# A change to a kernel

A Trainium2 kernel in Tile for eight cores. Each change is traced through the code before it is run; then its result is given, and at the end why.

## The inputs

From the reference program:

~~~python
kernel_name = 'mk_macaron_d2_jaxref_r8_aea6db'
~~~

The reference program's inputs, by name, type and shape, before any split over the cores:

~~~text
L0_attn_x: bfloat16 [8, 512, 128]
L0_attn_Wq: bfloat16 [128, 128]
L0_attn_bq: bfloat16 [128]
L0_attn_Wk: bfloat16 [128, 128]
L0_attn_bk: bfloat16 [128]
L0_attn_Wv: bfloat16 [128, 128]
L0_attn_bv: bfloat16 [128]
L0_attn_Wl: bfloat16 [128, 128]
L0_attn_bl: bfloat16 [128]
L0_attn_Wo: bfloat16 [128, 128]
L0_attn_bo: bfloat16 [128]
L0_ffn_w_router: bfloat16 [128, 8]
L0_ffn_w1: bfloat16 [8, 128, 512]
L0_ffn_b1: bfloat16 [8, 512]
L0_ffn_w2: bfloat16 [8, 512, 128]
L0_ffn_b2: bfloat16 [8, 128]
L1_attn_W_in: bfloat16 [128, 512]
L1_attn_W_conv: bfloat16 [256, 1, 3]
L1_attn_W_xproj: bfloat16 [256, 96]
L1_attn_W_dt: bfloat16 [64, 256]
L1_attn_b_dt: bfloat16 [256]
L1_attn_W_out: bfloat16 [256, 128]
L1_attn_ln_g: bfloat16 [256]
L1_attn_ln_b: bfloat16 [256]
L1_ffn_router_w: bfloat16 [128, 16]
L1_ffn_gate_w: bfloat16 [16, 128, 64]
L1_ffn_up_w: bfloat16 [16, 128, 64]
L1_ffn_down_w: bfloat16 [16, 64, 128]
L1_ffn_shared_gate_w: bfloat16 [128, 128]
L1_ffn_shared_up_w: bfloat16 [128, 128]
L1_ffn_shared_down_w: bfloat16 [128, 128]
~~~

## The kernel

This version passes the check below.

~~~python
import concourse.bass as bass
from concourse import mybir
from concourse.masks import make_identity
AF = mybir.ActivationFunctionType
ALU = mybir.AluOpType
AX = mybir.AxisListType
f32 = mybir.dt.float32
bf = mybir.dt.bfloat16
i32 = mybir.dt.int32
f32r = mybir.dt.float32r
T = 512
E = 128
def input_shard_spec():
    return {"L0_attn_x": (("core_a", "core_b", "hbm"), None, None)}
class K:
    def __init__(self, tc, ins, outs):
        self.tc, self.nc, self.ins, self.outs = tc, tc.nc, ins, outs
    def load(self):
        nc, ins, w = self.nc, self.ins, self.wp
        self.x_in = []
        for h in range(2):
            t = w.tile([128, 2, E], bf, name=f"x_in{h}")
            nc.sync.dma_start(out=t[:], in_=ins["L0_attn_x"][0, h * 256:(h + 1) * 256].rearrange("(p u) e -> p u e", u=2))
            self.x_in.append(t)
        self.b1r = w.tile([1, 8, 512], bf, name="b1r")
        nc.scalar.dma_start(out=self.b1r[:], in_=ins["L0_ffn_b1"].rearrange("(o i) h -> o i h", o=1))
        self.wr0 = w.tile([128, 8], bf, name="wr0")
        nc.scalar.dma_start(out=self.wr0[:], in_=ins["L0_ffn_w_router"][:, :])
        self.b2 = w.tile([8, 128], bf, name="b2")
        nc.scalar.dma_start(out=self.b2[:], in_=ins["L0_ffn_b2"][:, :])
        self.w1, self.w2 = [], []
        for q in range(4):
            a = w.tile([128, 2, 512], bf, name=f"w1_{q}")
            nc.sync.dma_start(out=a[:], in_=ins["L0_ffn_w1"][2 * q:2 * q + 2].rearrange("i p h -> p i h"))
            b = w.tile([128, 2, 4, 128], bf, name=f"w2_{q}")
            nc.sync.dma_start(out=b[:], in_=ins["L0_ffn_w2"][2 * q:2 * q + 2].rearrange("i (c p) e -> p i c e", p=128))
            for j in range(2):
                self.w1.append(a[:, j, :])
                self.w2.append(b[:, j])
    def load_rest(self):
        nc, ins, w = self.nc, self.ins, self.wp
        aw = self.aw = {}
        for n in ("Wq", "Wk", "Wv", "Wl", "Wo"):
            aw[n] = w.tile([128, 128], bf, name=n)
            nc.gpsimd.dma_start(out=aw[n][:], in_=ins["L0_attn_" + n][:, :])
        brow = self.brow = w.tile([1, 5, 128], bf, name="brow")
        for j, n in enumerate(("bq", "bk", "bv", "bl", "bo")):
            nc.sync.dma_start(out=brow[:, j, :], in_=ins["L0_attn_" + n].rearrange("(o e) -> o e", o=1))
        self.wr1 = w.tile([128, 16], bf, name="wr1")
        nc.gpsimd.dma_start(out=self.wr1[:], in_=ins["L1_ffn_router_w"][:, :])
        self.gw = w.tile([128, 18, 64], bf, name="gw")
        self.uw = w.tile([128, 18, 64], bf, name="uw")
        self.dw = w.tile([128, 9, 128], bf, name="dw")
        nc.sync.dma_start(out=self.gw[:, 0:16, :], in_=ins["L1_ffn_gate_w"].rearrange("i h f -> h i f"))
        nc.sync.dma_start(out=self.gw[:, 16:18, :], in_=ins["L1_ffn_shared_gate_w"].rearrange("h (i f) -> h i f", f=64))
        nc.sync.dma_start(out=self.uw[:, 0:16, :], in_=ins["L1_ffn_up_w"].rearrange("i h f -> h i f"))
        nc.sync.dma_start(out=self.uw[:, 16:18, :], in_=ins["L1_ffn_shared_up_w"].rearrange("h (i f) -> h i f", f=64))
        nc.sync.dma_start(out=self.dw[:, 0:8, :], in_=ins["L1_ffn_down_w"].rearrange("(q i) f h -> (i f) q h", i=2))
        nc.sync.dma_start(out=self.dw[:, 8, :], in_=ins["L1_ffn_shared_down_w"][:, :])
        self.win = w.tile([128, 512], bf, name="win")
        nc.sync.dma_start(out=self.win[:], in_=ins["L1_attn_W_in"][:, :])
        self.wcv = w.tile([128, 256, 3], bf, name="wcv")
        nc.sync.dma_start(out=self.wcv[:], in_=ins["L1_attn_W_conv"].rearrange("(o d) i k -> o d (i k)", o=1).broadcast_to([128, 256, 3]))
        self.wxp = w.tile([128, 2, 96], bf, name="wxp")
        nc.sync.dma_start(out=self.wxp[:], in_=ins["L1_attn_W_xproj"].rearrange("(c p) j -> p c j", p=128))
        self.wdt = w.tile([64, 256], bf, name="wdt")
        nc.sync.dma_start(out=self.wdt[:], in_=ins["L1_attn_W_dt"][:, :])
        vrow = self.vrow = w.tile([6, 128], bf, name="vrow")
        for j, n in enumerate(("b_dt", "ln_g", "ln_b")):
            nc.sync.dma_start(out=vrow[2 * j:2 * j + 2, :], in_=ins["L1_attn_" + n].rearrange("(c p) -> c p", p=128))
        self.wout = w.tile([128, 2, 128], bf, name="wout")
        nc.sync.dma_start(out=self.wout[:], in_=ins["L1_attn_W_out"].rearrange("(c p) e -> p c e", p=128))
    def consts(self):
        nc, w = self.nc, self.wp
        self.idf = w.tile([128, 128], f32, name="idf")
        make_identity(nc, self.idf[:])
        self.idb = w.tile([128, 128], bf, name="idb")
        nc.vector.tensor_copy(self.idb[:], self.idf[:])
        self.ones = w.tile([128, 128], bf, name="ones")
        nc.gpsimd.memset(self.ones[:], 1.0)
        self.nmean = w.tile([128, 128], bf, name="nmean")
        nc.gpsimd.memset(self.nmean[:], -1.0 / 128)
        self.pmean = w.tile([1, 128], bf, name="pmean")
        nc.gpsimd.memset(self.pmean[:], 1.0 / 128)
        self.mhalf = w.tile([128, 2], f32, name="mhalf")
        nc.vector.memset(self.mhalf[:], -0.5)
        self.epsc = w.tile([128, 1], f32, name="epsc")
        nc.vector.memset(self.epsc[:], 1e-5)
        self.wr0f = w.tile([128, 8], f32, name="wr0f")
        nc.vector.tensor_copy(self.wr0f[:], self.wr0[:])
        self.w1p = [w.tile([128, 512], bf, name=f"w1p{i}") for i in range(8)]
    def fold_b1(self, i):
        nc = self.nc
        pw = self.mid.tile([128, 512], f32, name="pw1", tag="mid")
        nc.tensor.matmul(pw[:], self.nmean[:], self.w1[i], start=True, stop=False)
        nc.tensor.matmul(pw[:], self.pmean[:], self.b1r[:, i, :], start=False, stop=True)
        nc.vector.tensor_tensor(self.w1p[i][:], pw[:], self.w1[i], ALU.add)
    def prep_attn(self):
        nc, w, aw = self.nc, self.wp, self.aw
        pt = self.mid.tile([128, 2, 128], bf, name="pt", tag="mid")
        nc.tensor.transpose(pt[:, 0, :], aw["Wk"][:], self.idb[:])
        nc.tensor.transpose(pt[:, 1, :], aw["Wv"][:], self.idb[:])
        wt = w.tile([128, 2, 128], bf, name="wkvT")
        nc.vector.tensor_copy(wt[:], pt[:])
        pw = self.mid.tile([128, 2, 128], f32, name="pw", tag="mid")
        for j in range(2):
            nc.tensor.matmul(pw[:, j, :], wt[:, j, :], aw["Wl"][:], start=True, stop=True)
        self.wkr = w.tile([128, 128], f32r, name="wkr")
        nc.vector.tensor_copy(self.wkr[:], pw[:, 0, :])
        self.wv = w.tile([128, 128], f32r, name="wvv")
        nc.vector.tensor_copy(self.wv[:], pw[:, 1, :])
        self.wor = w.tile([128, 128], f32r, name="wor")
        nc.gpsimd.tensor_copy(self.wor[:], aw["Wo"][:])
        self.wqr = w.tile([128, 128], f32r, name="wqr")
        nc.gpsimd.tensor_copy(self.wqr[:], aw["Wq"][:])
        one = self.ones[0:1, 0:1]
        pc = self.mid.tile([128, 3], f32, name="pc", tag="mid")
        for j in range(3):
            nc.tensor.matmul(pc[:, j:j + 1], self.brow[:, j, :], one, start=True, stop=True)
        bc = w.tile([128, 3], bf, name="bcol")
        nc.vector.tensor_copy(bc[:], pc[:])
        pk = self.mid.tile([128, 1], f32, name="pk", tag="mid")
        nc.tensor.matmul(pk[:], aw["Wl"][:], bc[:, 1:2], start=True, stop=False)
        nc.tensor.matmul(pk[:], self.brow[:, 3, :], one, start=False, stop=True)
        self.bqk = w.tile([128, 2], f32, name="bqk")
        nc.vector.tensor_copy(self.bqk[:, 0:1], pc[:, 0:1])
        nc.vector.tensor_copy(self.bqk[:, 1:2], pk[:])
        pv = self.mid.tile([128, 2, 128], f32, name="pv", tag="mid")
        nc.tensor.matmul(pv[:, 0, :], bc[:, 2:3].broadcast_to([128, 128]), aw["Wl"][:], start=True, stop=False)
        nc.tensor.matmul(pv[:, 0, :], self.ones[0:1, :], self.brow[:, 3, :], start=False, stop=True)
        nc.tensor.matmul(pv[:, 1, :], self.ones[0:1, :], self.brow[:, 4, :], start=True, stop=True)
        self.bvo = w.tile([128, 2, 128], f32, name="bvo")
        nc.vector.tensor_copy(self.bvo[:], pv[:])
        self.hm = w.tile([128, 4], f32, name="hm")
        nc.vector.tensor_reduce(self.hm[:], self.idf[:].rearrange("p (g i d) -> p i g d", i=4, d=8), axis=AX.XY, op=ALU.add)
    def prep_ffn1(self):
        nc, w = self.nc, self.wp
        self.wr1f = w.tile([128, 16], f32, name="wr1f")
        nc.gpsimd.tensor_copy(self.wr1f[:], self.wr1[:])
        self.sel = w.tile([16, 16, 64], bf, name="sel")
        nc.gpsimd.tensor_copy(self.sel[:], self.idf[:16, 0:16].unsqueeze(2).broadcast_to([16, 16, 64]))
    def prep_mamba(self):
        nc, w = self.nc, self.wp
        self.wc3 = w.tile([128, 3, 256], f32r, name="wc3")
        for k in range(3):
            nc.gpsimd.tensor_tensor(self.wc3[:, k, :], self.win[:, 0:256], self.wcv[:, :, k], ALU.mult)
        self.wzr = w.tile([128, 256], f32r, name="wzr")
        nc.gpsimd.tensor_copy(self.wzr[:], self.win[:, 256:512])
        self.onr = w.tile([128, 128], f32r, name="onr")
        nc.gpsimd.tensor_copy(self.onr[:], self.ones[:])
        px = self.mid.tile([64, 2, 128], bf, name="px", tag="mid")
        for c in range(2):
            nc.tensor.transpose(px[:, c, :], self.wxp[:, c, 0:64], self.idb[:])
        wxT = w.tile([64, 2, 128], bf, name="wxT")
        nc.vector.tensor_copy(wxT[:], px[:])
        pw = self.mid.tile([128, 2, 256], f32, name="pw2", tag="mid")
        for c in range(2):
            nc.tensor.matmul(pw[:, c, :], wxT[:, c, :], self.wdt[:], start=True, stop=True)
        self.wdc = w.tile([128, 2, 256], f32r, name="wdc")
        nc.vector.tensor_copy(self.wdc[:], pw[:])
        bs = w.tile([128, 2], f32, name="bs")
        nc.vector.tensor_reduce(bs[:], self.wxp[:, :, 64:80], axis=AX.X, op=ALU.add)
        cm = w.tile([128, 2], f32, name="cm")
        nc.vector.tensor_reduce(cm[:], self.wxp[:, :, 80:96], axis=AX.X, op=ALU.add)
        nc.vector.tensor_scalar(cm[:], cm[:], 1.0 / 16, None, ALU.mult)
        self.wB = w.tile([128, 2, 128], f32r, name="wB")
        self.wC = w.tile([128, 2, 8, 16], f32r, name="wC")
        for c in range(2):
            nc.vector.tensor_scalar(self.wB[:, c, :], self.ones[:], bs[:, c:c + 1], 1.0 / 256, ALU.mult, ALU.mult)
            nc.vector.tensor_scalar(self.wC[:, c], self.wxp[:, c, 80:96].unsqueeze(1).broadcast_to([128, 8, 16]), cm[:, c:c + 1], None, ALU.subtract)
        pv = self.mid.tile([128, 6], bf, name="pvr", tag="mid")
        nc.tensor.transpose(pv[:], self.vrow[:], self.idb[:6, :6])
        self.vc = w.tile([128, 6], f32, name="vc")
        nc.vector.tensor_copy(self.vc[:], pv[:])
    def ln(self, x):
        nc = self.nc
        s = self.sm
        st = s.tile([128, 2, 6], f32, name="st")
        mv = s.tile([128, 2, 2], f32, name="mv")
        for u in range(2):
            nc.vector.bn_stats(st[:, u, :], x[:, u, :])
        for u in range(2):
            nc.vector.bn_aggr(mv[:, u, :], st[:, u, :])
        v = s.tile([128, 2], f32, name="v")
        nc.vector.tensor_scalar(v[:], mv[:, :, 1], 1e-5, None, ALU.add)
        y = s.tile([128, 2], f32, name="rstd")
        nc.gpsimd.tensor_tensor(y[:], v[:], self.mhalf[:], ALU.pow)
        xn = self.act.tile([128, 2, E], f32, name="xnf")
        for u in range(2):
            nc.vector.tensor_scalar(xn[:, u, :], x[:, u, :], mv[:, u, 0:1], y[:, u:u + 1], ALU.subtract, ALU.mult)
        return xn
    def transposed(self, xn):
        pt = self.mid.tile([128, 256], f32, name="pxT", tag="mid")
        for u in range(2):
            self.nc.tensor.transpose(pt[:, u * 128:(u + 1) * 128], xn[:, u, :], self.idf[:])
        return pt
    def router(self, xTf, wr, n, half):
        nc, s = self.nc, self.sm
        pl = self.mid.tile([128, 2, n], f32, name="pl", tag="mid")
        for u in range(2):
            nc.tensor.matmul(pl[:, u, :], xTf[:, u * 128:(u + 1) * 128], wr[:], start=True, stop=True)
        m8 = s.tile([128, 2, 8], f32, name="m8")
        for u in range(2):
            nc.vector.max(m8[:, u, :], pl[:, u, :])
        d = s.tile([128, 2, n], f32, name=f"d{n}")
        nc.vector.tensor_tensor(d[:], pl[:], m8[:, :, 0:1].broadcast_to([128, 2, n]), ALU.subtract)
        mk = s.tile([128, 2, n], f32, name=f"mk{n}")
        nc.vector.tensor_tensor(mk[:], pl[:], m8[:, :, 1:2].broadcast_to([128, 2, n]), ALU.is_ge)
        yield 1
        th = s.tile([128, 2, n], f32, name=f"th{n}")
        nc.scalar.activation(th[:], d[:], AF.Tanh, scale=0.5)
        den = s.tile([128, 2, n], f32, name=f"den{n}")
        nc.vector.tensor_scalar(den[:], th[:], -1.0, 1.0, ALU.mult, ALU.add)
        rd = s.tile([128, 2, n], f32, name=f"rd{n}")
        nc.vector.reciprocal(rd[:], den[:])
        ex = s.tile([128, 2, n], f32, name=f"ex{n}")
        nc.vector.scalar_tensor_tensor(ex[:], th[:], 1.0, rd[:], ALU.add, ALU.mult)
        sm = s.tile([128, 2], f32, name="esum")
        nc.vector.tensor_reduce(sm[:], ex[:], axis=AX.X, op=ALU.add)
        nc.vector.scalar_tensor_tensor(mk[:], mk[:], half, ex[:], ALU.mult, ALU.mult)
        rs = s.tile([128, 2], f32, name="ers")
        nc.vector.reciprocal(rs[:], sm[:])
        c = s.tile([128, 2, n], f32, name=f"c{n}")
        nc.vector.tensor_tensor(c[:], mk[:], rs[:].unsqueeze(2).broadcast_to([128, 2, n]), ALU.mult)
        yield 2
        pc = self.mid.tile([n, 256], f32, name="pcT", tag="mid")
        for u in range(2):
            nc.tensor.transpose(pc[:, u * 128:(u + 1) * 128], c[:, u, :], self.idf[:])
        cT = s.tile([n, 256], bf, name=f"cT{n}")
        nc.vector.tensor_copy(cT[:], pc[:])
        yield 1
        return c, cT
    def ffn0(self, fold):
        nc = self.nc
        st = [None, None]
        def pre(h, x):
            xn = self.ln(x)
            yield 3
            pt = self.transposed(xn)
            xT = self.act.tile([128, 256], bf, name="xT1")
            nc.vector.tensor_scalar(xT[:], pt[:], 1.0, None, ALU.add)
            xTf = self.act.tile([128, 256], f32, name="xTf")
            nc.scalar.copy(xTf[:], pt[:])
            st[h] = [xT, None, None]
            yield 1
            c, cT = yield from self.router(xTf, self.wr0f, 8, 0.5)
            pb = self.mid.tile([128, 2, 128], f32, name="pb2", tag="mid")
            for u in range(2):
                nc.tensor.matmul(pb[:, u, :], cT[:, u * 128:(u + 1) * 128], self.b2[:], start=True, stop=True)
            acc = self.res.tile([128, 2, E], f32, name="acc")
            nc.vector.tensor_tensor(acc[:], pb[:], x[:], ALU.add)
            st[h] = [xT, c, acc]
        def unit(h, i):
            d = {}
            def head():
                self.need(lambda: st[h] is not None)
                xT = st[h][0]
                if fold and h == 0 and i + 2 < 8:
                    self.fold_b1(i + 2)
                d["h"] = hh = self.hp.tile([128, 4, 256], bf, name="h")
                ph = self.big.tile([128, 4, 256], f32, name="ph", tag="big")
                for ch in range(4):
                    nc.tensor.matmul(ph[:, ch, :], self.w1p[i][:, ch * 128:(ch + 1) * 128], xT[:], start=True, stop=True)
                nc.scalar.activation(hh[:], ph[:], AF.Gelu_apprx_tanh)
            def tail():
                self.need(lambda: st[h][1] is not None)
                xT, c, acc = st[h]
                hh = d["h"]
                po = self.mid.tile([128, 2, 128], f32, name="po", tag="mid")
                for u in range(2):
                    for ch in range(4):
                        nc.tensor.matmul(po[:, u, :], hh[:, ch, u * 128:(u + 1) * 128], self.w2[i][:, ch, :], start=(ch == 0), stop=(ch == 3))
                for u in range(2):
                    nc.vector.scalar_tensor_tensor(acc[:, u, :], po[:, u, :], c[:, u, i:i + 1], acc[:, u, :], ALU.mult, ALU.add)
            return head, tail
        return pre, lambda h: [unit(h, i) for i in range(8)], self.now(lambda h: st[h][2])
    def attn(self):
        nc = self.nc
        qms, kTs, vas, xbs, os = [None] * 2, [None] * 2, [None] * 2, [None] * 2, [None] * 2
        sc = 1.0 / (8.0 ** 0.5)
        def pre(h, x):
            xn = self.ln(x)
            yield 3
            pt = self.transposed(xn)
            xT = self.act.tile([128, 256], f32r, name="xTr")
            nc.vector.tensor_copy(xT[:], pt[:])
            yield 1
            pqk = self.mid.tile([128, 2, 256], f32, name="pqk", tag="mid")
            nc.tensor.matmul(pqk[:, 0, :], self.wqr[:], xT[:], start=True, stop=True)
            nc.tensor.matmul(pqk[:, 1, :], self.wkr[:], xT[:], start=True, stop=True)
            kT = self.one.tile([128, 256], f32r, name=f"kT{h}")
            nc.scalar.activation(kT[:], pqk[:, 1, :], AF.Identity, bias=self.bqk[:, 1:2])
            qm = self.one.tile([128, 4, 256], f32r, name=f"qm{h}")
            for i in range(4):
                nc.vector.tensor_scalar(qm[:, i, :], pqk[:, 0, :], self.bqk[:, 0:1], self.hm[:, i:i + 1], ALU.add, ALU.mult)
            pv = self.mid.tile([128, 2, 128], f32, name="pvv", tag="mid")
            for u in range(2):
                nc.tensor.matmul(pv[:, u, :], xT[:, u * 128:(u + 1) * 128], self.wv[:], start=True, stop=True)
            vf = self.act.tile([128, 2, 16, 8], f32, name="vf")
            nc.vector.tensor_tensor(vf[:], pv[:].rearrange("p n (h d) -> p n h d", d=8),
                                    self.bvo[:, 0:1, :].rearrange("p o (h d) -> p o h d", d=8).broadcast_to([128, 2, 16, 8]), ALU.add)
            va = self.one.tile([128, 2, 16, 17], bf, name=f"va{h}")
            nc.gpsimd.memset(va[:, :, :, 16:17], 1.0)
            nc.vector.tensor_copy(va[:, :, :, 0:8], vf[:])
            nc.gpsimd.tensor_tensor(va[:, :, :, 8:16], vf[:], va[:, :, :, 0:8], ALU.subtract)
            xb = self.res.tile([128, 2, E], f32, name="xb")
            nc.gpsimd.tensor_tensor(xb[:], x[:], self.bvo[:, 1:2, :].broadcast_to([128, 2, E]), ALU.add)
            qms[h], kTs[h], vas[h], xbs[h] = qm, kT, va, xb
        def units(qh):
            order = [(i, kh, g) for ip in (0, 2) for kh in range(2) for i in (ip, ip + 1) for g in range(2)]
            pos, started, d = {}, set(), {}
            def unit(i, kh, g):
                def head():
                    self.need(lambda: vas[kh] is not None and vas[qh] is not None)
                    ps = self.big.tile([128, 2, 2, 256], f32, name="ps", tag="big")
                    for k in range(2):
                        for j in range(2):
                            r = 32 * (2 * g + j)
                            nc.tensor.matmul(ps[:, j, k, :], kTs[kh][r:r + 32, k * 128:(k + 1) * 128], qms[qh][r:r + 32, i, :], start=True, stop=True)
                    p = self.pp.tile([128, 2, 2, 256], bf, name="p")
                    nc.scalar.activation(p[:], ps[:], AF.Exp, scale=sc)
                    d[i, kh, g] = p
                def tail():
                    if os[qh] is None:
                        os[qh] = self.act.tile([128, 2, 4, 4, 8], f32, name="o")
                    if i not in pos:
                        pos[i] = self.mid.tile([128, 2, 4, 17], f32, name="pav", tag="mid")
                    po, o, p = pos[i], os[qh], d[i, kh, g]
                    for j in range(2):
                        hj = 2 * g + j
                        for k in range(2):
                            for u in range(2):
                                nc.tensor.matmul(po[:, u, hj, :], p[:, j, k, u * 128:(u + 1) * 128], vas[kh][:, k, 4 * hj + i, :],
                                                 start=i not in started, stop=(kh == 1 and k == 1), skip_group_check=True)
                                started.add(i)
                    if kh == 1 and g == 1:
                        rc = self.sm.tile([128, 2, 4], f32, name="rc")
                        nc.vector.reciprocal(rc[:], po[:, :, :, 16])
                        num = self.sm.tile([128, 2, 4, 8], f32, name="num")
                        for u in range(2):
                            nc.vector.tensor_reduce(num[:, u], po[:, u, :, 0:16].rearrange("p j (s d) -> p j d s", s=2), axis=AX.X, op=ALU.add)
                        nc.vector.tensor_tensor(o[:, :, :, i, :], num[:], rc[:].unsqueeze(3).broadcast_to([128, 2, 4, 8]), ALU.mult)
                return head, tail
            return [unit(*k) for k in order]
        def post(qh):
            o = os[qh]
            yield 1
            pt = self.mid.tile([128, 2, 128], f32, name="poT", tag="mid")
            for u in range(2):
                nc.tensor.transpose(pt[:, u, :], o[:, u].rearrange("p j i d -> p (j i d)"), self.idf[:])
            oT = self.act.tile([128, 2, 128], f32r, name="oT")
            nc.vector.tensor_copy(oT[:], pt[:])
            yield 1
            pr = self.mid.tile([128, 2, 128], f32, name="pr", tag="mid")
            for u in range(2):
                nc.tensor.matmul(pr[:, u, :], oT[:, u, :], self.wor[:], start=True, stop=True)
            xo = self.res.tile([128, 2, E], f32, name="xo")
            nc.vector.tensor_tensor(xo[:], pr[:], xbs[qh][:], ALU.add)
            return xo
        return pre, units, post
    def ffn1(self):
        nc = self.nc
        st = [None, None]
        def pre(h, x):
            xn = self.ln(x)
            yield 3
            pt = self.transposed(xn)
            xT = self.act.tile([128, 256], bf, name="xT2")
            nc.scalar.copy(xT[:], pt[:])
            xTf = self.act.tile([128, 256], f32, name="xTf")
            nc.vector.tensor_copy(xTf[:], pt[:])
            st[h] = [xT, None, None, None, x]
            yield 1
            c, cT = yield from self.router(xTf, self.wr1f, 16, 0.5)
            st[h][2] = cT
        def units(h):
            first = [True]
            def unit(us):
                d = {}
                n = len(us)
                def head():
                    self.need(lambda: st[h] is not None and (us == [8] or st[h][2] is not None))
                    xT, _, cT, _, x = st[h]
                    pg = self.big.tile([128, 2, 2, 256], f32, name="pg", tag="big")
                    for k, u in enumerate(us):
                        nc.tensor.matmul(pg[:, 0, k, :], self.gw[:, 2 * u:2 * u + 2, :], xT[:], start=True, stop=True)
                    for k, u in enumerate(us):
                        nc.tensor.matmul(pg[:, 1, k, :], self.uw[:, 2 * u:2 * u + 2, :], xT[:], start=True, stop=True)
                    sg = self.pp.tile([128, 2, 256], bf, name="sg")
                    nc.scalar.activation(sg[:, 0:n], pg[:, 0, 0:n], AF.Silu)
                    d["it"] = it = self.pp.tile([128, 2, 256], bf, name="it")
                    if us == [8]:
                        nc.vector.scalar_tensor_tensor(it[:, 0], pg[:, 1, 0], 0.5, sg[:, 0], ALU.mult, ALU.mult)
                    else:
                        pc = self.mid.tile([128, 2, 256], f32, name="pcb", tag="mid")
                        for k, u in enumerate(us):
                            nc.tensor.matmul(pc[:, k, :], self.sel[:, 2 * u:2 * u + 2, :], cT[:], start=True, stop=True)
                        cb = self.pp.tile([128, 2, 256], bf, name="cb")
                        nc.scalar.copy(cb[:], pc[:])
                        t1 = self.pp.tile([128, 2, 256], bf, name="t1")
                        nc.vector.tensor_tensor(t1[:], pg[:, 1], sg[:], ALU.mult)
                        (nc.gpsimd if us[0] in (0, 4) else nc.vector).tensor_tensor(it[:], t1[:], cb[:], ALU.mult)
                def tail():
                    if st[h][3] is None:
                        st[h][3] = self.mid.tile([128, 2, 128], f32, name="pd", tag="mid")
                    pd = st[h][3]
                    for k, u in enumerate(us):
                        for v in range(2):
                            nc.tensor.matmul(pd[:, v, :], d["it"][:, k, v * 128:(v + 1) * 128], self.dw[:, u, :],
                                             start=first[0], stop=(u == 7), skip_group_check=True)
                            first[0] = False
                return head, tail
            return [unit(us) for us in ([8], [0, 1], [2, 3], [4, 5], [6, 7])]
        def post(h):
            xo = self.res.tile([128, 2, E], f32, name="xo1")
            self.nc.vector.tensor_tensor(xo[:], st[h][3][:], st[h][4][:], ALU.add)
            return xo
        return pre, units, self.now(post)
    def mamba_stage(self):
        nc = self.nc
        xs, out = [None, None], []
        box = {}
        def pre(h, x):
            if h == 0:
                box["xT"] = xT = self.one.tile([128, T + 2], f32r, name="xTp")
                nc.gpsimd.memset(xT[:, 0:1].bitcast(f32), 0.0)
                nc.gpsimd.memset(xT[:, T + 1:T + 2].bitcast(f32), 0.0)
            xT = box["xT"]
            xn = self.ln(x)
            yield 3
            pt = self.transposed(xn)
            nc.vector.tensor_copy(xT[:, 1 + 256 * h:257 + 256 * h].rearrange("e (p u) -> e u p", u=2), pt[:].rearrange("e (u p) -> e u p", u=2))
            xs[h] = x
        def units(h):
            def go():
                self.need(lambda: xs[1] is not None)
                out.extend(self.mamba(box["xT"], xs))
            return [(go, lambda: None)] if h == 0 else []
        return pre, units, self.now(lambda h: out[h])
    def mamba(self, xT, x):
        nc = self.nc
        px = self.big.tile([128, 2, T], f32, name="pxs", tag="big")
        for c in range(2):
            for k in range(3):
                nc.tensor.matmul(px[:, c, :], self.wc3[:, k, c * 128:(c + 1) * 128], xT[:, k:k + T], start=(k == 0), stop=(k == 2))
        xs = self.one.tile([128, 2, T], f32r, name="xs")
        nc.scalar.activation(xs[:], px[:], AF.Silu)
        pz = self.big.tile([128, 2, T], f32, name="pz", tag="big")
        for c in range(2):
            nc.tensor.matmul(pz[:, c, :], self.wzr[:, c * 128:(c + 1) * 128], xT[:, 1:T + 1], start=True, stop=True)
        sz = self.one.tile([128, 2, T], bf, name="sz")
        nc.scalar.activation(sz[:], pz[:], AF.Silu)
        pdt = self.big.tile([128, 2, T], f32, name="pdt", tag="big")
        for m in range(2):
            for c in range(2):
                nc.tensor.matmul(pdt[:, m, :], self.wdc[:, c, m * 128:(m + 1) * 128], xs[:, c, :], start=(c == 0), stop=(c == 1))
        dt = self.one.tile([128, 2, T], f32r, name="dt")
        for m in range(2):
            nc.scalar.activation(dt[:, m, :], pdt[:, m, :], AF.Softplus, bias=self.vc[:, m:m + 1])
        psd = self.mid.tile([128, T], f32, name="psd", tag="mid")
        for m in range(2):
            nc.tensor.matmul(psd[:], self.onr[:], dt[:, m, :], start=(m == 0), stop=(m == 1))
        dec = self.one.tile([128, T], f32, name="dec")
        nc.scalar.activation(dec[:], psd[:], AF.Exp, scale=-1.0 / 256)
        pB = self.mid.tile([128, T], f32, name="pB", tag="mid")
        for c in range(2):
            nc.tensor.matmul(pB[:], self.wB[:, c, :], xs[:, c, :], start=(c == 0), stop=(c == 1))
        pM = self.mid.tile([128, T], f32, name="pM", tag="mid")
        for c in range(2):
            nc.tensor.matmul(pM[:], self.onr[:], xs[:, c, :], start=(c == 0), stop=(c == 1))
        bsb = self.one.tile([128, T], f32, name="bsb")
        nc.vector.tensor_copy(bsb[:], pB[:])
        bx = self.one.tile([128, T], f32, name="bx")
        nc.vector.tensor_tensor(bx[:], pM[:], bsb[:], ALU.mult)
        S = self.one.tile([128, T], f32, name="S")
        nc.vector.tensor_tensor_scan(S[:], dec[:], bx[:], 0.0, ALU.mult, ALU.add)
        pC = self.mid.tile([128, T], f32, name="pC", tag="mid")
        for c in range(2):
            nc.tensor.matmul(pC[:], self.wC[:, c], xs[:, c, :], start=(c == 0), stop=(c == 1))
        yc = self.one.tile([128, T], f32, name="yc")
        nc.vector.tensor_tensor(yc[:], pC[:], S[:], ALU.mult)
        sq = self.one.tile([128, T], f32r, name="sq")
        nc.vector.tensor_tensor(sq[:], yc[:], yc[:], ALU.mult)
        pV = self.mid.tile([128, T], f32, name="pV", tag="mid")
        nc.tensor.matmul(pV[:], self.onr[:], sq[:], start=True, stop=True)
        lv = self.one.tile([128, T], f32, name="lv")
        nc.scalar.activation(lv[:], pV[:], AF.Ln, scale=1.0 / 128, bias=self.epsc[:])
        rs = self.one.tile([128, T], f32, name="rsd")
        nc.scalar.activation(rs[:], lv[:], AF.Exp, scale=-0.5)
        yn = self.one.tile([128, T], bf, name="yn")
        nc.vector.tensor_tensor(yn[:], yc[:], rs[:], ALU.mult)
        yf = self.one.tile([128, 2, T], bf, name="yf")
        for c in range(2):
            yg = self.one.tile([128, T], bf, name="yg")
            nc.vector.tensor_scalar(yg[:], yn[:], self.vc[:, 2 + c:3 + c], self.vc[:, 4 + c:5 + c], ALU.mult, ALU.add)
            nc.vector.tensor_tensor(yf[:, c, :], yg[:], sz[:, c, :], ALU.mult)
        out = []
        for h in range(2):
            po = self.mid.tile([128, 2, 128], f32, name="pmo", tag="mid")
            for u in range(2):
                for c in range(2):
                    nc.tensor.matmul(po[:, u, :], yf[:, c, 256 * h:256 * h + 256].rearrange("d (p u) -> d u p", u=2)[:, u], self.wout[:, c, :], start=(c == 0), stop=(c == 1))
            xo = self.res.tile([128, 2, E], f32, name="xom")
            nc.vector.tensor_tensor(xo[:], po[:], x[h][:], ALU.add)
            out.append(xo)
        return out
    def run(self):
        tc, nc = self.tc, self.nc
        with (
            tc.sbuf_pool(name="wp", bufs=1) as self.wp,
            tc.sbuf_pool(name="sm", bufs=3) as self.sm,
            tc.sbuf_pool(name="act", bufs=2) as self.act,
            tc.sbuf_pool(name="one", bufs=1) as self.one,
            tc.sbuf_pool(name="res", bufs=4) as self.res,
            tc.sbuf_pool(name="hp", bufs=3) as self.hp,
            tc.sbuf_pool(name="pp", bufs=3) as self.pp,
            tc.psum_pool(name="big", bufs=2) as self.big,
            tc.psum_pool(name="mid", bufs=4) as self.mid,
        ):
            self.load()
            self.consts()
            self.load_rest()
            x = []
            for h in range(2):
                t = self.res.tile([128, 2, E], f32, name="x0")
                nc.vector.tensor_copy(t[:], self.x_in[h][:])
                x.append(t)
            stages = [
                (lambda: [self.fold_b1(i) for i in range(2)], self.ffn0(True)),
                (self.prep_attn, self.attn()),
                (lambda: None, self.ffn0(False)),
                (self.prep_ffn1, self.ffn1()),
                (self.prep_mamba, self.mamba_stage()),
                (lambda: None, self.ffn1()),
            ][:globals().get("STAGE", 6)]
            self.bg = []
            with tc.manual_schedule(engines={mybir.EngineType.PE, mybir.EngineType.Activation}):
                self.drive(stages, x)
    def now(self, f):
        def gen(*a):
            return f(*a)
            yield
        return gen
    def tick(self, force=False):
        for b in list(self.bg):
            if force or b[1] <= 1:
                try:
                    b[1] = next(b[0])
                except StopIteration:
                    self.bg.remove(b)
            else:
                b[1] -= 1
    def need(self, cond):
        while not cond():
            assert self.bg
            self.tick(True)
    def drive(self, stages, x):
        stages[0][0]()
        pend = []
        def spawn(g):
            self.bg.append([g, 0])
        def chain(n, h):
            xo = yield from stages[n][1][2](h)
            if n + 1 < len(stages):
                yield from stages[n + 1][1][0](h, xo)
            else:
                self.send(h, xo)
        for h in range(2):
            spawn(stages[0][1][0](h, x[h]))
        for n, (_, (pre, units, post)) in enumerate(stages):
            for h in range(2):
                us = units(h)
                for k, (head, tail) in enumerate(us):
                    head()
                    pend.append(tail)
                    while len(pend) > 1:
                        pend.pop(0)()
                    self.tick()
                    if n + 1 < len(stages) and h == 0 and k == len(us) // 2:
                        stages[n + 1][0]()
                last = pend.pop() if pend else (lambda: None)
                pend.append(lambda last=last, n=n, h=h: (last(), spawn(chain(n, h))))
                if len(us) < 2 or n + 1 == len(stages) or len(stages[n + 1][1][1](0)) == 1:
                    while pend:
                        pend.pop(0)()
            if len(us) < 2:
                pass
        while pend:
            pend.pop(0)()
        while self.bg:
            self.tick(True)
    def send(self, h, x):
        tc, nc = self.tc, self.nc
        ob = self.wp.tile([128, 2 * E], bf, name=f"ob{h}")
        nc.vector.tensor_copy(ob[:], x[:].rearrange("p n e -> p (n e)"))
        every = self.wp.tile([128, 8, 2 * E], bf, name=f"every{h}")
        with tc.collective(replica_groups=[list(range(8))], shared_outs=[every[:]], sems=1) as cc:
            (recv,) = cc.sems
            cc.remote_dma_broadcast_einops(every[:], ob[:], remote_sem=recv, repeat="R p f -> S p R f")
            cc.wait_inc(recv, 16, acquire=[every[:]])
        nc.sync.dma_start(out=self.outs[0][:, h * 256:(h + 1) * 256].rearrange("b (p u) e -> p b (u e)", u=2), in_=every[:])
def kernel(tc, ins, outs):
    K(tc, ins, outs).run()
~~~

## The check

Each version is built for the chip and then run in the instruction-level simulator with its race detector on. The run must end, and the outputs must be finite and agree with the reference within bounds. A version can fail by a data race, a semaphore race, a deadlock, NaN or inf, wrong values, a read of memory that it has not written, or a refusal by the build. The simulator fills memory that was never written with NaN and refuses most reads of bytes that still belong to an earlier tile. Tile gives a tile its slot at its first write; tiles of one tag take their slots in the order in which the code first writes them, while other ready work may be reordered; a deadlock over slots is found when the kernel is built.

## Change 1, to the kernel above

~~~diff
--- before.py
+++ after.py
@@ -10,6 +10,7 @@
 f32r = mybir.dt.float32r
 T = 512
 E = 128
+LIMIT = 75.0
 def input_shard_spec():
     return {"L0_attn_x": (("core_a", "core_b", "hbm"), None, None)}
 class K:
@@ -131,6 +132,11 @@
         nc.tensor.matmul(pv[:, 1, :], self.ones[0:1, :], self.brow[:, 4, :], start=True, stop=True)
         self.bvo = w.tile([128, 2, 128], f32, name="bvo")
         nc.vector.tensor_copy(self.bvo[:], pv[:])
+        h8 = w.tile([128, 16], f32, name="h8")
+        nc.vector.tensor_reduce(h8[:], self.idf[:].rearrange("p (g d) -> p g d", d=8), axis=AX.X, op=ALU.add)
+        self.bone = w.tile([128, 16, 8], bf, name="bone")
+        nc.vector.tensor_copy(self.bone[:], h8[:].unsqueeze(2).broadcast_to([128, 16, 8]))
+        self.nmax = w.tile([128, 2, 2], f32, name="nmax")
         self.hm = w.tile([128, 4], f32, name="hm")
         nc.vector.tensor_reduce(self.hm[:], self.idf[:].rearrange("p (g i d) -> p i g d", i=4, d=8), axis=AX.XY, op=ALU.add)
     def prep_ffn1(self):
@@ -278,6 +284,36 @@
         nc = self.nc
         qms, kTs, vas, xbs, os = [None] * 2, [None] * 2, [None] * 2, [None] * 2, [None] * 2
         sc = 1.0 / (8.0 ** 0.5)
+        nrm, flag = [False] * 2, []
+        def exact(qh):
+            o = os[qh]
+            ps = self.big.tile([128, 2, 256], f32, name="psx", tag="big")
+            mid = self.mid.tile([128, 512], f32, name="ptx", tag="mid")
+            pt = mid[:, 0:256].bitcast(bf).rearrange("p (a k) -> p a k", a=4)
+            po = mid[:, 256:273]
+            for hd in range(16):
+                j, i = hd // 4, hd % 4
+                r = 32 * j
+                for u in range(2):
+                    for kh in range(2):
+                        nc.tensor.matmul(ps[:, kh, :], qms[qh][r:r + 32, i, u * 128:(u + 1) * 128], kTs[kh][r:r + 32, :], start=True, stop=True)
+                    m = self.sm.tile([128, 1], f32, name="mrow")
+                    nc.vector.tensor_reduce(m[:], ps[:], axis=AX.XY, op=ALU.max)
+                    nb = self.sm.tile([128, 1], f32, name="nrow")
+                    nc.vector.tensor_scalar(nb[:], m[:], -sc, None, ALU.mult)
+                    p = self.pp.tile([128, 4, 128], bf, name="px")
+                    nc.scalar.activation(p[:].rearrange("q a k -> q (a k)"), ps[:].rearrange("q a k -> q (a k)"), AF.Exp, scale=sc, bias=nb[:])
+                    for a in range(4):
+                        nc.tensor.transpose(pt[:, a, :], p[:, a, :], self.idb[:])
+                    pT = self.pp.tile([128, 4, 128], bf, name="pTx")
+                    nc.vector.tensor_copy(pT[:], pt[:])
+                    for a in range(4):
+                        nc.tensor.matmul(po, pT[:, a, :], vas[a // 2][:, a % 2, hd, :], start=(a == 0), stop=(a == 3))
+                    rc = self.sm.tile([128, 1], f32, name="rcx")
+                    nc.vector.reciprocal(rc[:], po[:, 16:17])
+                    num = self.sm.tile([128, 8], f32, name="numx")
+                    nc.vector.tensor_reduce(num[:], po[:, 0:16].rearrange("p (s d) -> p d s", s=2), axis=AX.X, op=ALU.add)
+                    nc.vector.tensor_scalar(o[:, u, j, i, :], num[:], rc[:], None, ALU.mult)
         def pre(h, x):
             xn = self.ln(x)
             yield 3
@@ -293,6 +329,9 @@
             qm = self.one.tile([128, 4, 256], f32r, name=f"qm{h}")
             for i in range(4):
                 nc.vector.tensor_scalar(qm[:, i, :], pqk[:, 0, :], self.bqk[:, 0:1], self.hm[:, i:i + 1], ALU.add, ALU.mult)
+            sq = self.act.tile([128, 2, 256], bf, name="sqqk")
+            nc.scalar.activation(sq[:, 0, :], pqk[:, 0, :], AF.Square, bias=self.bqk[:, 0:1])
+            nc.gpsimd.tensor_tensor(sq[:, 1, :], kT[:].bitcast(f32), kT[:].bitcast(f32), ALU.mult)
             pv = self.mid.tile([128, 2, 128], f32, name="pvv", tag="mid")
             for u in range(2):
                 nc.tensor.matmul(pv[:, u, :], xT[:, u * 128:(u + 1) * 128], self.wv[:], start=True, stop=True)
@@ -306,6 +345,25 @@
             xb = self.res.tile([128, 2, E], f32, name="xb")
             nc.gpsimd.tensor_tensor(xb[:], x[:], self.bvo[:, 1:2, :].broadcast_to([128, 2, E]), ALU.add)
             qms[h], kTs[h], vas[h], xbs[h] = qm, kT, va, xb
+            yield 1
+            pn = self.mid.tile([128, 2, 256], f32, name="pn", tag="mid")
+            nc.tensor.matmul(pn[:], self.bone[:], sq[:], start=True, stop=True)
+            nc.vector.tensor_reduce(self.nmax[:, :, h], pn[:], axis=AX.X, op=ALU.max)
+            nrm[h] = True
+            if all(nrm):
+                mx = self.sm.tile([128, 2], f32, name="mxqk")
+                nc.vector.tensor_tensor(mx[:], self.nmax[:, :, 0], self.nmax[:, :, 1], ALU.max)
+                pr = self.sm.tile([128, 1], f32, name="prqk")
+                nc.vector.tensor_tensor(pr[:], mx[:, 0:1], mx[:, 1:2], ALU.mult)
+                yield 1
+                pp = self.mid.tile([1, 128], f32, name="ppqk", tag="mid")
+                nc.tensor.transpose(pp[:], pr[:], self.idf[:])
+                bm = self.sm.tile([1, 1], f32, name="bm")
+                nc.vector.tensor_reduce(bm[:], pp[:], axis=AX.X, op=ALU.max)
+                fl = self.sm.tile([1, 1], i32, name="fl")
+                nc.vector.tensor_scalar(fl[:], bm[:], LIMIT * LIMIT / (sc * sc), None, ALU.is_gt)
+                yield 2
+                flag.append(nc.values_load(fl[:], min_val=0, max_val=1, skip_runtime_bounds_check_because="the result of a comparison"))
         def units(qh):
             order = [(i, kh, g) for ip in (0, 2) for kh in range(2) for i in (ip, ip + 1) for g in range(2)]
             pos, started, d = {}, set(), {}
@@ -345,6 +403,9 @@
         def post(qh):
             o = os[qh]
             yield 1
+            self.need(lambda: flag)
+            with self.tc.If(flag[0] > 0):
+                exact(qh)
             pt = self.mid.tile([128, 2, 128], f32, name="poT", tag="mid")
             for u in range(2):
                 nc.tensor.transpose(pt[:, u, :], o[:, u].rearrange("p j i d -> p (j i d)"), self.idf[:])
~~~

### Trace

1. Hunks in order.
 - `LIMIT = 75.0` is a Python constant.
 - `prep_attn` gains `h8` [128,16] f32, `bone` [128,16,8] bf16 and `nmax` [128,2,2] f32 in pool `wp`.
 - `attn` gains `nrm`, `flag` and `exact(qh)`: PSUM `psx` (tag `big`), `ptx` (tag `mid`), `px`/`pTx` in `pp`, and small `sm` tiles.
 - `pre` gains `sq` [128,2,256] bf16, written by ScalarE and GpSimd.
 - After the `vas` assignment, `pre` gains PSUM `pn` and `ppqk`, tiles `mxqk`, `prqk`, `bm`, `fl`, and `nc.values_load`.
 - `post` gains `self.need(lambda: flag)` and `with self.tc.If(flag[0] > 0): exact(qh)`.

2. Constants. `h8[p,g]` sums `idf` over columns 8g..8g+7, so it is 1 where p//8 == g. `bone[p,g,d]` repeats it eight times. Hence `matmul(pn, bone, sq)` gives, on row m, the sum of `sq` over the 8 rows of head m//8: a squared head norm. `prep_attn` runs at unit 4 of stage 0, h=0, and `pre` of attention is spawned after that half's last unit, so `bone` is written earlier in program order. `idf` comes from `consts`.

3. Operands of `sq`. `nc.scalar.activation(sq[:, 0, :], pqk[:, 0, :], AF.Square, bias=...)` has ScalarE read PSUM, which is legal. `nc.gpsimd.tensor_tensor(sq[:, 1, :], kT[:].bitcast(f32), ...)` has both inputs and the output in SBUF, so GpSimd never touches PSUM. The halves are disjoint and both are written before the matmul on `sq`. `pn` is 2·256·4 = 2048 bytes, exactly one bank; the matmul has 512 columns, within the limit. Does ScalarE collide with VectorE's `qm` reads of `pqk`? Tile orders two engines on the same PSUM tile's bank, as it already must for `kT` and `qm`.

4. Flag chain. `tensor_reduce(self.nmax[:, :, h], pn[:], axis=AX.X)` fills h=0 and then h=1, four floats per partition in all. `nrm[h] = True` follows it, so the last finisher reads four written values. `mx` [128,2], then `pr` [128,1]; the transpose to `pp` [1,128] is f32 to f32 with a 128×128 identity. `bm` and `fl` are [1,1]. `is_gt` yields 0 or 1, stored as int32. The threshold 5625·8 = 45000 compares |q|²|k|² with (75/sc)², the intended bound.

5. Can `self.need(lambda: flag)` find `flag` empty? It runs inside a generator driven by `tick`, and `tick(True)` would call `next` on that same running generator, which is a Python error. Trip: units(0) has 16 units, and unit index 4 is the first with kh=1, whose head needs `vas[1]`, forcing ticks until it is set. After `vas[1]` come `yield 1`, `yield 1`, `yield 2`: three resumptions and one delay tick. Units 4..15 give twelve ticks. The chain for qh=0 is spawned only in units(1), k=0. `flag` is filled before then, so the condition is true at once and no nested tick happens. For qh=1 it is later still.

6. Slots at the first If. At units(1) k=0 the chain starts and yields 1. At k=1, head 1 and tail 0 precede the tick that enters the If. Live `mid` tiles are `pav` for i=0 and then `ptx`: two of four. `big`: all earlier `ps` tiles have been read by their `Exp` in program order, so `psx` finds a slot. `p` of units not yet tailed occupies its own tag; `px` and `pTx` are separate tags with three slots. Other generators hold no PSUM tile across a yield: `pl`, `pcT`, `pxT`, `pn` and `ppqk` are each consumed before the next yield.

7. Slots at the second If. It falls in the next stage's first units, after head 1 and tail 0. `ph` has been read by Gelu, `po` by the accumulation. `ptx` fits again, and `poT` comes after the block. No slot waits on an instruction behind the If.

8. An open accumulation crosses the first If: `pav` for h=1 has been started. Do the transposes in `exact` clear its bits? The Trainium skill's PSUM page says a `first_mm` clear covers the whole 2 KiB bank but only that bank. `ptx` and `psx` are other live tiles, padded to their own banks, so `pav` keeps its bits.

9. Inside `exact`, `pt` takes bytes 0..1023 of `ptx` and `po` 1024..1091, sharing one bank. In a trip the four transposes finish in issue order before the four `po` matmuls with `start=(a == 0)`; no transpose falls between those. The next trip's transposes may clear bits but not data, and Tile serialises PE against the VectorE reads of `po`. `ps` has two start=True matmuls on disjoint columns; the second clears bits, yet nothing accumulates there later. The bf16 transposes write even unit-step runs of 128, so each element lands at its own address.

10. Indices in `exact`. hd=0: j=0, i=0, r=0. hd=7: j=1, i=3, r=32. hd=15: j=3, i=3, r=96. The units use `4 * hj + i` for V, rows `32 * (2g+j)` and `o[:, :, :, i, :]`; `hd` and `o[:, u, j, i, :]` agree. Key chunk a=3 is kh=1, k=1: `vas[1][:, 1, hd, :]`, and columns 384..511 of `ps` match. `Exp(sc*s - sc*m)` has the correct sign, and column 16 of `va` gives the denominator. So a taken branch gives the same softmax.

11. If's order against neighbours. `o` is written by the tails, perhaps rewritten in the If, then transposed after it; Tile tracks the same tile. `flag[0]` is loaded outside any branch, so both Ifs have a value. Collectives stay outside the If, so a flag that differs by core leaves every core making the same two sends.

12. Space: new bytes per partition are about 336 in `wp`, 2048 in `act`, 6144 in `pp`, and a few hundred to a few KiB of small tiles with padding. The older tiles come to roughly 180 KiB against about 208 KiB usable, leaving well over 5 KiB.

13. Weighing. No certain fault was found. The riskiest new access is the If in the middle of an open `pav` group under manual PE and ScalarE order; separate banks and the two-of-four `mid` count close it. The exact treatment of `tc.If` under `manual_schedule` and the form of `values_load` are not printed, so a build refusal remains the chief residue. The forecast is a pass.

Verdict before the run: it passes the check (chance of passing: 80 in 100).

### Result

The version passed the check.

## Why change 1 passed

A near version deadlocked:

~~~text
concourse.bass_interp.DeadlockException: Deadlock detected!
Tile ptx_1102 (needed by I-1092, BassTileConditionalBlock from kernel.py::406) is waiting for a slot of tag 'mid' of pool 'mid' (bufs=4); only 1 of that tag's slots is held (by pav_1083), but this control-flow block can't start until as many are free as its body uses.
If the tiles on a line above must be live at the same time, raise bufs= for their tag or give some of them another tag.
Core 0, ins I-1926, InstMatmult from kernel.py::410 deadlocked waiting for instruction I-1586, InstTensorScalarPtr from kernel.py::315 to complete in instruction I-1926
[cut]
~~~

From that version to this one:

~~~diff
--- before.py
+++ after.py
@@ -288,9 +288,12 @@
         def exact(qh):
             o = os[qh]
+            ps = self.big.tile([128, 2, 256], f32, name="psx", tag="big")
+            mid = self.mid.tile([128, 512], f32, name="ptx", tag="mid")
+            pt = mid[:, 0:256].bitcast(bf).rearrange("p (a k) -> p a k", a=4)
+            po = mid[:, 256:273]
             for hd in range(16):
                 j, i = hd // 4, hd % 4
                 r = 32 * j
                 for u in range(2):
-                    ps = self.big.tile([128, 2, 256], f32, name="psx", tag="big")
                     for kh in range(2):
                         nc.tensor.matmul(ps[:, kh, :], qms[qh][r:r + 32, i, u * 128:(u + 1) * 128], kTs[kh][r:r + 32, :], start=True, stop=True)
@@ -301,12 +304,10 @@
                     p = self.pp.tile([128, 4, 128], bf, name="px")
                     nc.scalar.activation(p[:].rearrange("q a k -> q (a k)"), ps[:].rearrange("q a k -> q (a k)"), AF.Exp, scale=sc, bias=nb[:])
-                    pt = self.mid.tile([128, 4, 128], bf, name="ptx", tag="mid")
                     for a in range(4):
                         nc.tensor.transpose(pt[:, a, :], p[:, a, :], self.idb[:])
                     pT = self.pp.tile([128, 4, 128], bf, name="pTx")
                     nc.vector.tensor_copy(pT[:], pt[:])
-                    po = self.mid.tile([128, 17], f32, name="pox", tag="mid")
                     for a in range(4):
-                        nc.tensor.matmul(po[:], pT[:, a, :], vas[a // 2][:, a % 2, hd, :], start=(a == 0), stop=(a == 3))
+                        nc.tensor.matmul(po, pT[:, a, :], vas[a // 2][:, a % 2, hd, :], start=(a == 0), stop=(a == 3))
                     rc = self.sm.tile([128, 1], f32, name="rcx")
                     nc.vector.reciprocal(rc[:], po[:, 16:17])
~~~

The risky place is `with self.tc.If(flag[0] > 0): exact(qh)`, entered while the other half's `pav` is an open accumulation holding one `mid` slot. The message gives the deciding rule: a control-flow block cannot start until as many slots of a tag are free as its body uses.

Here the body writes one `mid` tile, `mid = self.mid.tile([128, 512], f32, name="ptx", tag="mid")`, made before `for hd in range(16)`. `pt` and `po` are views of it. One needed plus one held fits in `bufs=4`. Likewise one `psx` serves all 32 trips.

The near version made `ptx` and `pox` inside the loop: 2 tiles × 32 trips = 64 first writes of tag `mid`, rotating over the tag. Three of the four slots were free and the block still waited, so its body claims all four. The message fits: `ptx_1102` waits although "only 1 of that tag's slots is held (by pav_1083)". That `pav` is released only after its tail with `kh == 1 and g == 1`, which the code writes after the If. The last line before the cut shows the transpose written after the block (line 410) waiting for the write of `o` inside it (line 315). PE keeps the code's order under `manual_schedule`, so the remaining `pav` matmuls stay behind that transpose, and the cycle closes. Tile found it while building, so no program reached a chip.

Sharing one bank between `pt` and `po` stays sound because each trip's transposes precede its whole `po` group.

The trace in hindsight. The forecast was right. Step 6 decided it, counting `pav` and `ptx` as "two of four"; the message confirms that `pav` is the one slot held at a block. Step 13 named the same risk. The count was of live tiles; the stricter rule, that a block needs all the slots its body newly takes free before it starts, was not stated, though the count satisfies it.

Recounts agree: 32 trips, 2048 bytes for `pn`, `po` at 1024..1091, threshold 45000, 336 bytes in `wp`, 6144 in `pp`. Only step 12's "roughly 180 KiB" is low: the older tiles come to about 186 KiB, which still leaves well over 5 KiB.

Step 13's doubt about `tc.If` under `manual_schedule` and about `values_load` rested on unseen lines; the pass settles that both build. Whether the test inputs ever take the branch is not shown.

To carry over. When a Tile `If` is put between writes of a long-lived PSUM accumulator, count per tag the slots its body newly takes, including tiles made anew in a loop, and check that this many stay free beside the tiles released only after the block. Allocating once before the loop keeps that count at one.
